# A change to a kernel

A Trainium2 kernel in raw Bass. Each change is traced through the code before it is run; then its result is given, and at the end why.

## The inputs

The reference program's inputs, by name, type and shape:

~~~text
L0_attn_x: float32 [1, 2048, 512]
L0_attn_Wq: float32 [512, 512]
L0_attn_Wk: float32 [128, 512]
L0_attn_Wv: float32 [128, 512]
L0_attn_Wo: float32 [512, 512]
L0_ffn_router_w: float32 [512, 64]
L0_ffn_router_bias: float32 [64]
L0_ffn_wg: float32 [64, 512, 128]
L0_ffn_wu: float32 [64, 512, 128]
L0_ffn_wd: float32 [64, 128, 512]
L0_ffn_swg: float32 [2, 512, 512]
L0_ffn_swu: float32 [2, 512, 512]
L0_ffn_swd: float32 [2, 512, 512]
L0_c: float32 [1, 512]
L0_wmod: float32 [512, 3072]
~~~

## The kernel

This version passes the check below. Parts that the changes do not touch are left out, as marked.

~~~python
from contextlib import ExitStack
import concourse.bass as bass
from concourse import mybir
F32 = mybir.dt.float32
BF16 = mybir.dt.bfloat16
I32 = mybir.dt.int32
U32 = mybir.dt.uint32
ALU = mybir.AluOpType
ACT = mybir.ActivationFunctionType
AX = mybir.AxisListType
P = 128
T, C = 2048, 512
NT = T // P
KC = C // P
HS, NH, NKV = 32, 16, 4
HPG = NH // NKV
SINK = 4
WT = 3
E, F, TOPK = 64, 128, 4
# ... lines 20 to 26 stand in the diff
GT = T // GROUPS
SCALE = HS ** -0.5
KW = WT * P
SW = KW + SINK
class Chain:
    def __init__(self, eng, sem, base=0):
        self.eng, self.sem, self.base, self.n = eng, sem, base, 0
    def step(self, ins):
        ins.then_inc(self.sem, 1)
        self.n += 1
    def last(self):
        self.eng.wait_ge(self.sem, self.base + self.n)
def wait(eng, sem, value):
    if not (isinstance(value, int) and value <= 0):
        eng.wait_ge(sem, value)
def hold(eng, g):
    eng.sem_inc(g["s_held"][eng.engine.name], 1)
def rsqrt(dve, ch, out, var, tmp):
# ... lines 45 to 50 left out
    for _ in range(3):
# ... lines 52 to 58 left out
        ch.step(dve.tensor_tensor(out, out, t, ALU.mult))
    ch.last()
RSQRT_STEPS = 15
def build_kernel(nc, x, Wq, Wk, Wv, Wo, router_w, router_bias, wg, wu, wd, swg, swu, swd, cvec, wmod, out):
    stack = ExitStack()
    with stack:
        def sb(name, shape, dt=F32, ctx=stack):
            return ctx.enter_context(nc.sbuf_tensor(name, shape, dt))
        def ps(name, shape, dt=F32, ctx=stack):
            return ctx.enter_context(nc.psum_tensor(name, shape, dt))
        def sem(name):
            return stack.enter_context(nc.semaphore(name))
        x_t = x.rearrange("b (t p) c -> p (b t) c", p=P)
# ... lines 72 to 78 stand in the diff
        ones = sb("ones", [P, P])
        ga_row = sb("ga_row", [P, C])
        gb_row = sb("gb_row", [P, C])
        cb1_row = sb("cb1_row", [P, C])
        sb_row = sb("sb_row", [P, C])
        LG = sb("LG", [P, NT, E])
# ... lines 85 to 101 stand in the diff
            WoT = A("WoT", [P, KC, C])
            V = A("V", [P, NT, P])
            Q4 = A("Q4", [P, NH, T], BF16)
            K4 = A("K4", [P, NKV, T], BF16)
            rw = A("rw", [P, KC, E])
            rbias = A("rbias", [P, E])
            QT = A("QT", [P, GROUPS, 2, NKV, GT], BF16)
            KT = A("KT", [P, GROUPS, 2, GT], BF16)
            with ExitStack() as pro:
# ... lines 111 to 118 stand in the diff
            routed_experts(nc, tail, sb, ps, sem, locals())
        with ExitStack() as tail:
            combine(nc, tail, sb, ps, sem, locals())
def prologue(nc, ctx, sb, ps, sem, g):
    X, V, Q4, K4, WoT = (g[k] for k in ("X", "V", "Q4", "K4", "WoT"))
    QT, KT = g["QT"], g["KT"]
    ident, ones = g["ident"], g["ones"]
    s_in = g["s_in"]
    B = lambda name, shape, dt=F32: sb(name, shape, dt, ctx)
# ... lines 128 to 146 left out
    s_c, s_sc, s_scb, s_mod, s_modc, s_wt, s_wtc, s_dve, s_xh, s_tr, s_hT, s_q, s_k, s_v, s_hi, s_lo, s_vc, s_ln = (
# ... lines 148 to 157 left out
    XQ = NT // 4
    def parts(dst, h, b, part):
        tok = bass.ds(h % (XQ // 2) * (2 * P) + b * P, P)
# ... lines 161 to 163 left out
    def sweep(eng, tile):
        for i in range(2):
            tile(0, i, i)
        with eng.Fori(1, NT // 2 - 1) as h:
            for b in range(2):
                tile(h, h * 2 + b, b)
        for i in range(NT - 2, NT):
            tile(NT // 2 - 1, i, i % 2)
# ... lines 172 to 197 left out
        def _(pool):
            pool.memset(ident[:], 0.0).then_inc(g["s_ident"], 1)
            pool.memset(ones[:], 1.0).then_inc(g["s_ident"], 1)
            pool.wait_ge(g["s_ident"], 2)
            pool.affine_select(out=ident[:], in_=ident[:], compare_op=ALU.not_equal, fill=1.0, base=0,
                               pattern=[[-1, P]], channel_multiplier=1).then_inc(g["s_ident"], 1)
# ... lines 204 to 364 left out
def stack_group(sp, g, q):
    tok = slice(q * T // GROUPS, (q + 1) * T // GROUPS)
    for j in range(HPG):
        for r in range(4):
            rows, dst = slice(j * HS, (j + 1) * HS), slice(r * HS, (r + 1) * HS)
            sp.dma_start(g["Q4"][dst, j::HPG, tok], g["QT"][rows, q, r // 2]).then_inc(g["s_stacked"][q], 16)
            sp.dma_start(g["K4"][dst, j, tok], g["KT"][rows, q, r % 2]).then_inc(g["s_stacked"][q], 16)
def attention(nc, ctx, sb, ps, sem, g):
    X, V, Q4, K4, WoT = (g[k] for k in ("X", "V", "Q4", "K4", "WoT"))
    ident, LG = g["ident"], g["LG"]
    B = lambda name, shape, dt=F32: sb(name, shape, dt, ctx)
# ... lines 376 to 384 left out
    yT, t1, xh, h2, h2t = (room[:, 2 * HPG * KW + i * C:2 * HPG * KW + (i + 1) * C] for i in range(5))
    yT, h2t = yT.rearrange("p (u n) -> p u n", u=NKV), h2t.rearrange("p (k n) -> p k n", k=KC)
    skP = B("skP", [P, 2, HPG * SINK])
    skT = B("skT", [HPG * SINK, P])
# ... lines 389 to 395 stand in the diff
    stats = B("stats2", [P, 6])
    mv = B("mv2", [P, 2])
    rstd = B("rstd2", [P, 1])
    rt = B("rt2", [P, 2])
    v8 = B("v8", [P, 8])
    i8 = B("i8", [P, 8], U32)
    lgb = B("lgb", [P, E])
    psS = [ps(f"psS{i}", [P, C], F32, ctx) for i in range(2)]
    psT = [ps(f"psTa{i}", [P, C], F32, ctx) for i in range(2)]
    psO = ps("psO", [P, C], F32, ctx)
    psA = ps("psA", [P, C], F32, ctx)
    psX = ps("psX", [P, C], F32, ctx)
# ... lines 408 to 419 left out
    def ahead(qt, n, by):
        qt, n = qt + (n + by) // NH, (n + by) % NH
        return None if isinstance(qt, int) and qt >= NT else (qt, n)
    def sweep(eng, slot):
        for qt in range(WT):
            for n in range(NH):
                slot(qt, n)
        with eng.Fori(WT, NT - 1) as qt:
            for n in range(NH):
                slot(qt, n)
        for qt in range(NT - 1, NT + 2):
            for n in range(NH):
# ... lines 432 to 442 stand in the diff
            stack_group(sp, g, GROUPS - 1)
            sp.wait_ge(s_vs, 1)
# ... lines 445 to 454 stand in the diff
                sp.dma_start(g["h2t_cols"][bass.ds(i, 1)].rearrange("a p k n -> p (a k) n"), h2t[:]).then_inc(s_h2tw, 16)
            sp.wait_ge(s_h2w, 16 * NT)
# ... lines 457 to 463 stand in the diff
            def keep(m, lo, n, base, step, mult):
                pool.affine_select(out=mask[:, m, lo:lo + n], in_=mask[:, m, lo:lo + n], compare_op=ALU.is_ge,
                                   fill=-NEG, base=base, pattern=[[step, n]], channel_multiplier=mult).then_inc(s_mask, 1)
            keep(0, 0, P, 0, -1, 1)
# ... lines 468 to 474 left out
            def slot(qt, n):
                j, u = n % HPG, n // HPG
                if n == 2 and tile_in(qt, 0):
# ... lines 478 to 480 left out
                    pool.tensor_copy(Vc[:, 0:w], V[:, bass.ds(qt - (w - 1), w)]).then_inc(s_vcur, 1)
# ... lines 482 to 489 left out
                if n == 8 and tile_in(qt, 1):
                    Xr = X[:, bass.ds(qt - 1, 1)].rearrange("p a c -> p (a c)")
                    wait(pool, s_res, qt)
                    pool.tensor_tensor(Xr, Xr, t1[:], ALU.add).then_inc(s_x1, 1)
                if n == 15 and tile_in(qt, 1):
                    wait(pool, s_xh, qt)
                    pool.tensor_tensor(xh[:], xh[:], g["cb1_row"][:], ALU.mult).then_inc(s_scaled, 1)
# ... lines 497 to 502 left out
        def _(pe):
            def scores(qt, n):
                W, k0, m, sinks = shape_of(qt)
# ... lines 506 to 620 left out
        def _(dve):
# ... lines 622 to 638 left out
            def step(ins):
                ins.then_inc(s_st, 1)
# ... lines 641 to 691 left out
                    dve.tensor_copy(g["EIDX"][:, bass.ds(qt - 2, 1)].rearrange("p a c -> p (a c)"), i8[:])
            def slot(qt, n):
# ... lines 694 to 697 left out
                if j == 0 and tile_in(qt, back):
# ... lines 699 to 702 left out
                    dve.reciprocal(rden[:, v % 2], den[:, b:b + HPG]).then_inc(s_rden, 1)
# ... lines 704 to 707 left out
                if j == 0 and tile_in(qt, back):
                    wait(dve, s_rden, G + 1)
                    dve.tensor_copy(RB[:, v % 2], rden[:, v % 2].unsqueeze(2).broadcast_to([P, HPG, HS])).then_inc(s_rb, 1)
# ... lines 711 to 715 left out
                if j == 3 and tile_in(qt, back):
# ... lines 717 to 719 left out
                    dve.tensor_tensor(yT[:, v, :], yU[:, v % 2, :], psO[:, P:2 * P], ALU.mult).then_inc(s_y, 1)
                if n == 6 and tile_in(qt, 1):
                    wait(dve, s_part, qt * U)
                    wait(dve, s_x1, qt - 1)
                    dve.tensor_tensor(t1[:], psA[:], g["ga_row"][:], ALU.mult).then_inc(s_res, 1)
                if tile_in(qt, 1):
                    norm_steps(qt, n)
                if tile_in(qt, 2):
                    top_steps(qt, n)
            dve.wait_ge(s_mask, 8)
            dve.wait_ge(g["s_in"][9], 16)
# ... lines 731 to 741 stand in the diff
    OH = B("OH", [P, NT, TOPK, E])
    PR = B("PR", [P, NT, TOPK, E])
    M = B("M", [P, NT, E])
    MP = B("MP", [P, NT + 1, E])
    R = B("R", [P, NT, E])
    cnt_i = B("cnt_i", [P, E], I32)
    tiles = B("tiles", [P, E])
    incl = B("incl", [P, E])
    base = B("base", [P, E])
    lk = B("lk", [P, NT, TOPK])
    mxk = B("mxk", [P, NT])
    sumk = B("sumk", [P, NT])
    posf = B("posf", [P, NT, TOPK])
# ... lines 755 to 914 stand in the diff
                    if i >= 2:
                        pe.wait_ge(s_hid, i - 1)
                    for k in range(KC):
                        ins = pe.matmul(bank[i % 2][:].rearrange("p (t n) -> p t n", t=GT),
# ... lines 919 to 928 stand in the diff
                    if i >= 2:
                        pe.wait_ge(s_add, i - 1)
                    for c in range(NCH):
                        ins = pe.matmul(psY[i % 2][:], hid[:, c, t * P:(t + 1) * P], WD[:, c // HC, c % HC, :],
                                        start=(c == 0), stop=(c == NCH - 1))
# ... lines 934 to 946 stand in the diff
                for c in range(NCH):
                    i = n * NCH + c
# ... lines 949 to 954 stand in the diff
                    if i >= 2:
                        dve.wait_ge(s_t, i - 1)
# ... lines 957 to 962 stand in the diff
def routed_experts(nc, ctx, sb, ps, sem, g):
    B = lambda name, shape, dt=F32: sb(name, shape, dt, ctx)
    RING = 8
    ident = g["ident"]
    W = B("W", [P, RING, 2, KC, F])
    WD = B("rWD", [P, RING, C])
    XT = B("rX", [P, 2, C])
    xT = B("rxT", [P, 2, KC, P])
    sg = B("rsg", [P, 2, F])
    hid = B("rhid", [P, 2, F])
    hT = B("rhT", [P, 2, P])
    Y = B("rY", [P, 2, C])
    nothing = B("nothing", [P, C])
    psX = [ps(f"rpX{i}", [P, KC * P], F32, ctx) for i in range(2)]
    psGU = [ps(f"rpG{i}", [P, 2, F], F32, ctx) for i in range(2)]
    psH = ps("rpH", [P, P], F32, ctx)
    psY = [ps(f"rpY{i}", [P, C], F32, ctx) for i in range(2)]
# ... lines 980 to 986 stand in the diff
    wu_v = g["wu"].rearrange("e (p k) f -> e p (k f)", k=KC)
    MAXPAIRS, MINPAIRS = MAXT // 2, E // 2
    def sweep(eng, step, drain):
        pairs = eng.value_load(g["pairs"][0:1, 0:1], min_val=MINPAIRS, max_val=MAXPAIRS)
        for h in range(2):
            for b in range(2):
                step(h, b)
        with eng.Fori(2, MINPAIRS - 1) as h:
            for b in range(2):
                step(h, b)
        with eng.Fori(MINPAIRS - 1, MAXPAIRS) as h:
            with eng.If(h < pairs):
                for b in range(2):
                    step(h, b)
            with eng.If(h + 1 == pairs):
# ... lines 1002 to 1029 stand in the diff
                        landed(i, b - LAG)
                    else:
# ... lines 1032 to 1064 stand in the diff
                return pe.value_load(g["eid_row"][0:1, bass.ds(t, 1)], min_val=0, max_val=E - 1)
            def rows(h, t, b):
                pe.wait_ge(s_x[b], 16 * (h + 1))
                wait(pe, s_xt, t - 1)
                for k in range(KC):
                    ins = pe.transpose(psX[b][:, k * P:(k + 1) * P], XT[:, b, k::KC], ident[:])
                ins.then_inc(s_tr, 1)
            def gate_up(t, b, e):
                pe.wait_ge(s_wready, e + 1)
                pe.wait_ge(s_xt, t + 1)
                wait(pe, s_h, t - 1)
                slot = bass.ds(e % RING, 1)
# ... lines 1077 to 1080 left out
            def hidden(t, b):
                pe.wait_ge(s_h, t + 1)
                wait(pe, s_hc, t)
                pe.transpose(psH[:], hid[:, b], ident[:]).then_inc(s_ht, 1)
            def down(t, b, e):
                pe.wait_ge(s_hc, t + 1)
                wait(pe, s_y, t - 1)
                pe.matmul(psY[b][:], hT[:, b], WD[:, bass.ds(e % RING, 1)].rearrange("p a n -> p (a n)"),
                          start=True, stop=True).then_inc(s_down, 1)
            def step(h, b):
                t = h * 2 + b
                e1 = None if isinstance(h, int) and t == 0 else expert(t - 1)
                e2 = None if isinstance(h, int) and h == 0 else expert(t - 2)
                rows(h, t, b)
                if e2 is not None:
                    hidden(t - 2, b)
                if e1 is not None:
                    gate_up(t - 1, 1 - b, e1)
                if e2 is not None:
                    down(t - 2, b, e2)
            def drain(pairs):
                T2 = pairs * 2
                e1, e2 = expert(T2 - 1), expert(T2 - 2)
                hidden(T2 - 2, 0)
                gate_up(T2 - 1, 1, e1)
                down(T2 - 2, 0, e2)
                hidden(T2 - 1, 1)
                down(T2 - 1, 1, e1)
            sweep(pe, step, drain)
        @block.scalar
        def _(act):
            def rows(t, b):
                act.wait_ge(s_tr, t + 1)
                wait(act, s_gu, t - 1)
                act.activation(xT[:, b].rearrange("p k n -> p (k n)"), psX[b][:], ACT.Copy).then_inc(s_xt, 1)
            def silu(t, b):
# ... lines 1117 to 1129 stand in the diff
            def mult(t, b):
                dve.wait_ge(s_silu, t + 1)
                wait(dve, s_ht, t - 1)
                dve.tensor_tensor(hid[:, b], sg[:, b], psGU[b][:, 1, :], ALU.mult).then_inc(s_h, 1)
            def hidden(t, b):
                dve.wait_ge(s_ht, t + 1)
                wait(dve, s_down, t - 1)
                dve.tensor_copy(hT[:, b], psH[:]).then_inc(s_hc, 1)
            def output(h, t, b):
                dve.wait_ge(s_down, t + 1)
                wait(dve, s_yo[b], 16 * (h - 1))
                dve.tensor_tensor(Y[:, b], psY[b][:], g["gb_row"][:], ALU.mult).then_inc(s_y, 1)
            def step(h, b):
                t = h * 2 + b
                if not (isinstance(h, int) and h == 0):
                    hidden(t - 2, b)
                if not (isinstance(h, int) and t == 0):
                    mult(t - 1, 1 - b)
                if not (isinstance(h, int) and h == 0):
                    output(h, t - 2, b)
            def drain(pairs):
                T2 = pairs * 2
                hidden(T2 - 2, 0)
                mult(T2 - 1, 1)
                output(pairs, T2 - 2, 0)
                hidden(T2 - 1, 1)
                output(pairs, T2 - 1, 1)
            sweep(dve, step, drain)
def combine(nc, ctx, sb, ps, sem, g):
    X, GATE, POSI = (g[k] for k in ("X", "GATE", "POSI"))
    B = lambda name, shape, dt=F32: sb(name, shape, dt, ctx)
# ... lines 1161 to 1164 left out
    with nc.Block() as block:
        @block.gpsimd
        def _(pool):
            for t in range(NT):
                b = t % NB
                wait(pool, s_sum, t - NB + 1)
                for k in range(TOPK):
                    pool.indirect_dma_start(out=YR[:, b, k, :], out_offset=None, in_=g["slot_y"],
                                            in_offset=bass.IndirectOffsetOnAxis(ap=POSI[:, t, k:k + 1], axis=0)).then_inc(s_rows[b], 16)
        @block.vector
        def _(dve):
            ch = Chain(dve, s_c)
            for t in range(NT):
                b = t % NB
                dve.wait_ge(s_rows[b], 16 * TOPK * (t // NB + 1))
                for k in range(TOPK):
                    if k:
                        ch.last()
                    ins = dve.scalar_tensor_tensor(out=X[:, t], in0=YR[:, b, k, :], scalar=GATE[:, t, k:k + 1],
                                                   in1=X[:, t], op0=ALU.mult, op1=ALU.add)
                    if k < TOPK - 1:
                        ch.step(ins)
                ins.then_inc(s_sum, 1)
        @block.sync
        def _(sp):
            for t in range(NT):
                sp.wait_ge(s_sum, t + 1)
                sp.dma_start(g["out_t"][:, t], X[:, t]).then_inc(s_out, 16)
            sp.wait_ge(s_out, 16 * NT)
# ... lines 1194 to 1207 left out
    for i, (shape, dtype) in enumerate(_OUTS):
# ... lines 1209 to 1214 left out
~~~

## The check

Each version is built for the chip and then run in the instruction-level simulator with its race detector on. The run must end, and the outputs must be finite and agree with the reference within bounds. A version can fail by a data race, a semaphore race, a deadlock, NaN or inf, wrong values, a read of memory that it has not written, or a refusal by the build. The simulator fills memory that was never written with NaN and refuses most reads of bytes that still belong to an earlier tile.

## Change 1, to the kernel above

~~~diff
--- before.py
+++ after.py
@@ -20,7 +20,7 @@
 SH, HC = 2, 4
 MAXT = 128
 SLOTS = MAXT * P
-AHEAD_SLOTS = 2 * P
+AHEAD_TILES = 2
 EPS = 1e-5
 NEG = -1e30
 GROUPS = 4
@@ -72,7 +72,6 @@
         out_t = out.rearrange("b (t p) c -> p (b t) c", p=P)
         h2_rows = nc.dram_tensor("h2_rows", [NT, P, C], F32, kind="Internal").ap()
         h2t_cols = nc.dram_tensor("h2t_cols", [NT, P, KC, P], F32, kind="Internal").ap()
-        slot_x = nc.dram_tensor("slot_x", [SLOTS + AHEAD_SLOTS, C], F32, kind="Internal").ap()
         slot_y = nc.dram_tensor("slot_y", [SLOTS, C], F32, kind="Internal").ap()
         X = sb("X", [P, NT, C])
         ident = sb("ident", [P, P])
@@ -85,17 +84,16 @@
         EIDX = sb("EIDX", [P, NT, 8])
         GATE = sb("GATE", [P, NT, TOPK])
         POSI = sb("POSI", [P, NT, TOPK], I32)
+        TOKI = sb("TOKI", [P, MAXT + AHEAD_TILES], I32)
         tile_expert = nc.dram_tensor("tile_expert", [1, P], I32, kind="Internal").ap()
         eid_row = sb("eid_row", [1, P], I32)
         end_row = sb("end_row", [1, E], I32)
         pairs = sb("pairs", [1, 1], I32)
         s_tile_expert = sem("s_tile_expert")
-        s_held = {"DVE": sem("s_held_dve"), "Pool": sem("s_held_pool")}
+        s_held = {name: sem("s_held_" + name) for name in ("DVE", "Pool", "SP", "Activation")}
         s_ident = sem("s_ident")
         s_in = [sem(f"s_in{i}") for i in range(10)]
-        s_zero = sem("s_zero")
         s_stacked = [sem(f"s_stacked{i}") for i in range(GROUPS)]
-        s_slots_zeroed = sem("s_slots_zeroed")
         attn = ExitStack()
         with attn:
             A = lambda name, shape, dt=F32: sb(name, shape, dt, attn)
@@ -111,8 +109,6 @@
                 prologue(nc, pro, sb, ps, sem, locals())
             with ExitStack() as mid:
                 attention(nc, mid, sb, ps, sem, locals())
-        with ExitStack() as tail:
-            dispatch(nc, tail, sb, ps, sem, locals())
         with ExitStack() as tail:
             shared_experts(nc, tail, sb, ps, sem, locals())
         with ExitStack() as tail:
@@ -389,7 +385,6 @@
     Vs = B("Vs", [HPG * SINK, NKV, P])
     Vc = B("Vc", [P, WT, P])
     RB = B("RB", [P, 2, HPG, HS])
-    zeros = g["KT"][:].rearrange("p q r n -> p (q r n)").bitcast(F32)[:, 0:2 * C]
     rden = B("rden", [P, 2, HPG])
     s_rden = sem("a_rden")
     yU = B("yU", [P, 2, P])
@@ -432,11 +427,6 @@
                 slot(qt, n)
     def tile_in(qt, back):
         return not isinstance(qt, int) or 0 <= qt - back < NT
-    slots = g["slot_x"].rearrange("(n p r) c -> n p (r c)", p=P, r=2)
-    PIECES = SLOTS // (2 * P * NT)
-    def zero_rows(sp, i):
-        for m in range(PIECES if not isinstance(i, int) else (slots.shape[0] - PIECES * NT)):
-            sp.dma_start(slots[bass.ds(i * PIECES + m, 1)].rearrange("a p n -> (a p) n"), zeros).then_inc(g["s_slots_zeroed"], 16)
     with nc.Block() as block:
         @block.sync
         def _(sp):
@@ -445,10 +435,7 @@
             for j in range(HPG):
                 sp.dma_start(Vs[j * SINK:(j + 1) * SINK, :, j * HS:(j + 1) * HS],
                              V[0:SINK, 0, :].rearrange("p (g d) -> p g d", g=NKV)).then_inc(s_vs, 16)
-            sp.wait_ge(g["s_zero"], 1)
-            zero_rows(sp, NT)
             with sp.Fori(0, NT) as i:
-                zero_rows(sp, i)
                 sp.wait_ge(s_h2, i + 1)
                 sp.dma_start(g["h2_rows"][bass.ds(i, 1)].rearrange("a p c -> p (a c)"), h2[:]).then_inc(s_h2w, 16)
                 sp.wait_ge(s_h2c, i + 1)
@@ -457,7 +444,6 @@
             sp.wait_ge(s_h2tw, 16 * NT)
         @block.gpsimd
         def _(pool):
-            pool.memset(zeros, 0.0).then_inc(g["s_zero"], 1)
             pool.memset(Vs[:], 0.0).then_inc(s_vs, 1)
             pool.memset(mask[:], 0.0).then_inc(s_mask, 1)
             pool.wait_ge(s_mask, 1)
@@ -731,11 +717,28 @@
             for n in range(M_AHEAD):
                 masked(0, n)
             sweep(dve, slot)
-def dispatch(nc, ctx, sb, ps, sem, g):
-    LG, EIDX, GATE, POSI = (g[k] for k in ("LG", "EIDX", "GATE", "POSI"))
+def shared_experts(nc, ctx, sb, ps, sem, g):
+    X, LG, EIDX, GATE, POSI = (g[k] for k in ("X", "LG", "EIDX", "GATE", "POSI"))
     B = lambda name, shape, dt=F32: sb(name, shape, dt, ctx)
-    iota_i = B("iota_i", [P, E], I32)
-    iota_e = B("iota_e", [P, E])
+    GT = 4
+    NG = NT // GT
+    NCH = SH * HC
+    STEPS = NG * NCH
+    WG = B("WG", [P, SH, KC, HC * P])
+    WU = B("WU", [P, SH, KC, HC * P])
+    WD = B("WD", [P, SH, HC, C])
+    HT = B("HT", [P, 2, GT, KC, P])
+    sg = B("sg", [P, 2, C])
+    hid = B("hid", [P, NCH, C])
+    tmp = B("tmp", [P, 2, C])
+    psG = [ps(f"psG{i}", [P, C], F32, ctx) for i in range(2)]
+    psU = [ps(f"psU{i}", [P, C], F32, ctx) for i in range(2)]
+    psY = [ps(f"psY{i}", [P, C], F32, ctx) for i in range(2)]
+    s_w = [sem(f"h_w{i}") for i in range(3)]
+    s_ht = [sem(f"h_ht{i}") for i in range(2)]
+    s_gate, s_up, s_silu, s_hid, s_down, s_add, s_t = (sem("h_" + n) for n in ("gate", "up", "silu", "hid", "down", "add", "t"))
+    iota_i = B("iota_i", [P, P], I32)
+    iota_e = B("iota_e", [P, P])
     iota_pi = B("iota_pi", [P, 1], I32)
     iota_p = B("iota_p", [P, 1])
     before = B("before", [P, P])
@@ -755,160 +758,36 @@
     eid_f = B("eid_f", [P, 1])
     eid_i = B("eid_i", [P, 1], I32)
     cmp_e = B("cmp_e", [P, E])
-    HR = B("HR", [P, 2, C])
-    psR = [ps(f"psR{i}", [P, NT // 2, E], F32, ctx) for i in range(2)]
-    psC = ps("psC", [P, E], F32, ctx)
-    s_iota, s_bef, s_cnt, s_rank, s_d, s_lk, s_ek, s_eid, s_slots = (
-        sem("d_" + n) for n in ("iota", "bef", "cnt", "rank", "d", "lk", "ek", "eid", "slots"))
-    s_row = [sem(f"d_row{i}") for i in range(2)]
-    s_sent = [sem(f"d_sent{i}") for i in range(2)]
-    with nc.Block() as block:
-        @block.gpsimd
-        def _(pool):
-            pool.iota(iota_i[:], pattern=[[1, E]], base=0, channel_multiplier=0).then_inc(s_iota, 1)
-            pool.iota(iota_pi[:], pattern=[[0, 1]], base=0, channel_multiplier=1).then_inc(s_iota, 1)
-            pool.memset(before[:], 1.0).then_inc(s_bef, 1)
-            pool.wait_ge(s_bef, 1)
-            pool.affine_select(out=before[:], in_=before[:], compare_op=ALU.is_ge, fill=0.0, base=-1,
-                               pattern=[[1, P]], channel_multiplier=-1).then_inc(s_bef, 1)
-            pool.wait_ge(g["s_slots_zeroed"], 16 * ((SLOTS + AHEAD_SLOTS) // (2 * P)))
-            pool.wait_ge(s_slots, 1)
-            for t in range(NT):
-                b = t % 2
-                pool.wait_ge(s_row[b], 16 * (t // 2 + 1))
-                for k in range(TOPK):
-                    pool.indirect_dma_start(out=g["slot_x"], out_offset=bass.IndirectOffsetOnAxis(ap=POSI[:, t, k:k + 1], axis=0),
-                                            in_=HR[:, b, :], in_offset=None).then_inc(s_sent[b], 16)
-            for b in range(2):
-                pool.wait_ge(s_sent[b], 16 * TOPK * (NT // 2))
-        @block.sync
-        def _(sp):
-            for t in range(NT):
-                b = t % 2
-                if t >= 2:
-                    sp.wait_ge(s_sent[b], 16 * TOPK * (t // 2))
-                sp.dma_start(HR[:, b, :], g["h2_rows"][t]).then_inc(s_row[b], 16)
-        @block.scalar
-        def _(act):
-            act.wait_ge(s_lk, 1)
-            act.activation(lk[:], lk[:], ACT.Exp).then_inc(s_ek, 1)
-            act.wait_ge(s_eid, 1)
-            act.dma_start(g["tile_expert"].rearrange("a p -> p a"), eid_i[:]).then_inc(g["s_tile_expert"], 16)
-            act.wait_ge(g["s_tile_expert"], 16)
-            act.dma_start(g["eid_row"][:], g["tile_expert"]).then_inc(g["s_tile_expert"], 16)
-            act.wait_ge(g["s_tile_expert"], 32)
-        @block.tensor
-        def _(pe):
-            pe.wait_ge(s_cnt, 1)
-            pe.wait_ge(s_bef, 2)
-            pe.matmul(psC[:], g["ones"][:], MP[:, NT, :], start=True, stop=True).then_inc(s_rank, 1)
-            for h in range(2):
-                t = slice(h * NT // 2, (h + 1) * NT // 2)
-                pe.matmul(psR[h][:], before[:], M[:, t, :], start=True, stop=False)
-                pe.matmul(psR[h][:], g["ones"][:], MP[:, t, :], start=False, stop=True).then_inc(s_rank, 1)
-        @block.vector
-        def _(dve):
-            ch = Chain(dve, s_d)
-            dve.wait_ge(s_iota, 2)
-            ch.step(dve.tensor_copy(iota_e[:], iota_i[:]))
-            ch.step(dve.tensor_copy(iota_p[:], iota_pi[:]))
-            ch.step(dve.memset(MP[:, 0, :], 0.0))
-            ch.last()
-            for k in range(TOPK):
-                ch.step(dve.tensor_tensor(OH[:, :, k, :], iota_e[:].unsqueeze(1).broadcast_to([P, NT, E]),
-                                          EIDX[:, :, k:k + 1].broadcast_to([P, NT, E]), ALU.is_equal))
-            ch.last()
-            ch.step(dve.tensor_tensor(M[:], OH[:, :, 0, :], OH[:, :, 1, :], ALU.add))
-            for k in range(2, TOPK):
-                ch.last()
-                ch.step(dve.tensor_tensor(M[:], M[:], OH[:, :, k, :], ALU.add))
-            for t in range(NT):
-                ch.last()
-                ins = dve.tensor_tensor(MP[:, t + 1, :], MP[:, t, :], M[:, t, :], ALU.add)
-                if t < NT - 1:
-                    ch.step(ins)
-            ins.then_inc(s_cnt, 1)
-            for k in range(TOPK):
-                ch.step(dve.tensor_tensor(PR[:, :, k, :], OH[:, :, k, :], LG[:], ALU.mult))
-            ch.last()
-            ch.step(dve.tensor_reduce(lk[:], PR[:], AX.X, ALU.add))
-            ch.last()
-            ch.step(dve.tensor_reduce(mxk[:], lk[:], AX.X, ALU.max))
-            ch.last()
-            dve.tensor_tensor(lk[:], lk[:], mxk[:].unsqueeze(2).broadcast_to([P, NT, TOPK]), ALU.subtract).then_inc(s_lk, 1)
-            dve.wait_ge(s_ek, 1)
-            ch.step(dve.tensor_reduce(sumk[:], lk[:], AX.X, ALU.add))
-            ch.last()
-            ch.step(dve.reciprocal(sumk[:], sumk[:]))
-            ch.last()
-            ch.step(dve.tensor_tensor(GATE[:], lk[:], sumk[:].unsqueeze(2).broadcast_to([P, NT, TOPK]), ALU.mult))
-            dve.wait_ge(s_rank, 1)
-            ch.step(dve.tensor_scalar(cnt_i[:], psC[:], 1.0, float(P - 1), ALU.max, ALU.add))
-            ch.last()
-            ch.step(dve.tensor_scalar(cnt_i[:], cnt_i[:], 7, None, ALU.arith_shift_right))
-            ch.last()
-            ch.step(dve.tensor_copy(tiles[:], cnt_i[:]))
-            ch.step(dve.memset(base[:], 1.0))
-            ch.last()
-            ch.step(dve.tensor_tensor_scan(incl[:], base[:], tiles[:], 0.0, ALU.mult, ALU.add))
-            ch.last()
-            ch.step(dve.tensor_tensor(base[:], incl[:], tiles[:], ALU.subtract))
-            ch.step(dve.tensor_copy(g["end_row"][:], incl[0:1, :]))
-            ch.step(dve.tensor_scalar(g["pairs"][:], incl[0:1, E - 1:E], 1.0, None, ALU.add))
-            ch.last()
-            ch.step(dve.tensor_scalar(g["pairs"][:], g["pairs"][:], 1, None, ALU.arith_shift_right))
-            ch.step(dve.tensor_scalar(cmp_e[:], incl[:], iota_p[:], None, ALU.is_le))
-            ch.last()
-            ch.step(dve.tensor_reduce(eid_f[:], cmp_e[:], AX.X, ALU.add))
-            ch.step(dve.tensor_scalar(base[:], base[:], float(P), None, ALU.mult))
-            ch.last()
-            dve.tensor_scalar(eid_i[:], eid_f[:], float(E - 1), None, ALU.min).then_inc(s_eid, 1)
-            for h in range(2):
-                dve.wait_ge(s_rank, 2 + h)
-                t = slice(h * NT // 2, (h + 1) * NT // 2)
-                ch.step(dve.tensor_tensor(R[:, t, :], psR[h][:], base[:].unsqueeze(1).broadcast_to([P, NT // 2, E]), ALU.add))
-            ch.last()
-            for k in range(TOPK):
-                ch.step(dve.tensor_tensor(PR[:, :, k, :], OH[:, :, k, :], R[:], ALU.mult))
-            ch.last()
-            ch.step(dve.tensor_reduce(posf[:], PR[:], AX.X, ALU.add))
-            ch.last()
-            dve.tensor_copy(POSI[:], posf[:]).then_inc(s_slots, 1)
-def shared_experts(nc, ctx, sb, ps, sem, g):
-    X = g["X"]
-    B = lambda name, shape, dt=F32: sb(name, shape, dt, ctx)
-    GT = 4
-    NG = NT // GT
-    WG = B("WG", [P, 2, KC, SH * HC * P // 2])
-    WU = B("WU", [P, 2, KC, SH * HC * P // 2])
-    WD = B("WD", [P, SH, HC, C])
-    HT = B("HT", [P, 2, GT, KC, P])
-    sg = B("sg", [P, 2, C])
-    hid = B("hid", [P, SH * HC, C])
-    tmp = B("tmp", [P, 2, C])
-    psG = [ps(f"psG{i}", [P, C], F32, ctx) for i in range(2)]
-    psU = [ps(f"psU{i}", [P, C], F32, ctx) for i in range(2)]
-    psY = [ps(f"psY{i}", [P, C], F32, ctx) for i in range(2)]
-    s_w = [sem(f"h_w{i}") for i in range(3)]
-    s_ht = [sem(f"h_ht{i}") for i in range(2)]
-    s_gate, s_up, s_silu, s_hid, s_down, s_add, s_t = (sem("h_" + n) for n in ("gate", "up", "silu", "hid", "down", "add", "t"))
-    NCH = SH * HC
+    slot_i = B("slot_i", [P, 2, NT, TOPK], I32)
+    slot_f = B("slot_f", [P, 2, NT, TOPK])
+    place = B("place", [P, 2, TOPK, P], BF16)
+    where = B("where", [P, 2, TOPK, P])
+    token = B("token", [P, 2, 2, TOPK, P], BF16)
+    psR = [ps(f"psR{i}", [P, C], F32, ctx) for i in range(2)]
+    s_iota, s_bef, s_cnt, s_rank, s_d, s_lk, s_ek, s_eid, s_seen, s_place, s_table, s_toks = (
+        sem("d_" + n) for n in ("iota", "bef", "cnt", "rank", "d", "lk", "ek", "eid", "seen", "place", "table", "toks"))
+    COUNT_AT, RANK_AT, TABLE_AT = 5, 8, 16
     with nc.Block() as block:
         @block.sync
         def _(sp):
             sp.dma_start(WG[:], g["swg"].rearrange("s (p k) h -> p s k h", k=KC)).then_inc(s_w[0], 16)
             sp.dma_start(WU[:], g["swu"].rearrange("s (p k) h -> p s k h", k=KC)).then_inc(s_w[1], 16)
-            sp.dma_start(WD[:], g["swd"].rearrange("s (c p) n -> p s c n", p=P)).then_inc(s_w[2], 16)
             for n in range(NG):
                 if n >= 2:
                     sp.wait_ge(s_up, NCH * (n - 1))
                 for t in range(GT):
                     sp.dma_start(HT[:, n % 2, t], g["h2t_cols"][n * GT + t]).then_inc(s_ht[n % 2], 16)
+                if n == 0:
+                    sp.dma_start(WD[:], g["swd"].rearrange("s (c p) n -> p s c n", p=P)).then_inc(s_w[2], 16)
+            sp.wait_ge(s_eid, 1)
+            sp.dma_start(g["tile_expert"].rearrange("a p -> p a"), eid_i[:]).then_inc(g["s_tile_expert"], 16)
+            sp.wait_ge(g["s_tile_expert"], 16)
+            sp.dma_start(g["eid_row"][:], g["tile_expert"]).then_inc(g["s_tile_expert"], 16)
+            sp.wait_ge(g["s_tile_expert"], 32)
         @block.tensor
         def _(pe):
             pe.wait_ge(s_w[0], 16)
             pe.wait_ge(s_w[1], 16)
-            pe.wait_ge(s_w[2], 16)
             def up(n, c):
                 i = n * NCH + c
                 for w, bank, done in ((WG, psG, s_gate), (WU, psU, s_up)):
@@ -919,10 +798,38 @@
                                         w[:, c // HC, k, (c % HC) * P:(c % HC + 1) * P],
                                         HT[:, n % 2, :, k, :], start=(k == 0), stop=(k == KC - 1))
                     ins.then_inc(done, 1)
+            def dispatch_step(m):
+                if m == COUNT_AT:
+                    pe.wait_ge(s_cnt, 1)
+                    pe.wait_ge(s_bef, 2)
+                    pe.matmul(psR[0][:, 0:E], g["ones"][:], MP[:, NT, :], start=True, stop=True).then_inc(s_rank, 1)
+                if m == RANK_AT:
+                    for h in (1, 0):
+                        if h == 0:
+                            pe.wait_ge(s_seen, 1)
+                        t = slice(h * NT // 2, (h + 1) * NT // 2)
+                        bank = psR[h][:].rearrange("p (t e) -> p t e", e=E)
+                        pe.matmul(bank, before[:], M[:, t, :], start=True, stop=False)
+                        pe.matmul(bank, g["ones"][:], MP[:, t, :], start=False, stop=True).then_inc(s_rank, 1)
+                if m > TABLE_AT:
+                    t = m - TABLE_AT - 1
+                    if t == 0:
+                        pe.wait_ge(s_seen, 2)
+                    pe.wait_ge(s_place, t + 1)
+                    for k in range(TOPK):
+                        for half in range(2):
+                            ins = pe.matmul(psR[1][:, 0:P], place[:, t % 2, k], token[:, t % 2, half, k],
+                                            start=(t + k + half == 0), stop=(t == NT - 1 and k == TOPK - 1 and half == 1))
+                    ins.then_inc(s_table, 1)
             for n in range(NG):
                 pe.wait_ge(s_ht[n % 2], 16 * GT * (n // 2 + 1))
                 for c in range(NCH):
                     up(n, c)
+                    dispatch_step(n * NCH + c)
+                if n == NG - 1:
+                    dispatch_step(STEPS)
+                if n == 0:
+                    pe.wait_ge(s_w[2], 16)
                 pe.wait_ge(s_hid, NCH * (n + 1))
                 for t in range(GT):
                     i = n * GT + t
@@ -934,13 +841,120 @@
                     ins.then_inc(s_down, 1)
         @block.scalar
         def _(act):
-            for i in range(NG * NCH):
+            for i in range(STEPS):
                 act.wait_ge(s_gate, i + 1)
                 if i >= 2:
                     act.wait_ge(s_hid, i - 1)
                 act.activation(sg[:, i % 2], psG[i % 2][:], ACT.Silu).then_inc(s_silu, 1)
+                if i == RANK_AT:
+                    act.wait_ge(s_lk, 1)
+                    act.activation(lk[:], lk[:], ACT.Exp).then_inc(s_ek, 1)
         @block.vector
         def _(dve):
+            ch = Chain(dve, s_d)
+            def dispatch_step(m):
+                if m == 0:
+                    dve.wait_ge(s_iota, 2)
+                    ch.step(dve.tensor_copy(iota_e[:], iota_i[:]))
+                    ch.step(dve.tensor_copy(iota_p[:], iota_pi[:]))
+                    ch.step(dve.memset(MP[:, 0, :], 0.0))
+                    ch.last()
+                if m < 2:
+                    for k in (2 * m, 2 * m + 1):
+                        ch.step(dve.tensor_tensor(OH[:, :, k, :], iota_e[:, 0:E].unsqueeze(1).broadcast_to([P, NT, E]),
+                                                  EIDX[:, :, k:k + 1].broadcast_to([P, NT, E]), ALU.is_equal))
+                if m == 2:
+                    ch.last()
+                    ch.step(dve.tensor_tensor(M[:], OH[:, :, 0, :], OH[:, :, 1, :], ALU.add))
+                    for k in range(2, TOPK):
+                        ch.last()
+                        ch.step(dve.tensor_tensor(M[:], M[:], OH[:, :, k, :], ALU.add))
+                if m == 3:
+                    for t in range(NT):
+                        ch.last()
+                        ins = dve.tensor_tensor(MP[:, t + 1, :], MP[:, t, :], M[:, t, :], ALU.add)
+                        if t < NT - 1:
+                            ch.step(ins)
+                    ins.then_inc(s_cnt, 1)
+                if 4 <= m < 6:
+                    for k in (2 * (m - 4), 2 * (m - 4) + 1):
+                        ch.step(dve.tensor_tensor(PR[:, :, k, :], OH[:, :, k, :], LG[:], ALU.mult))
+                if m == 6:
+                    ch.last()
+                    ch.step(dve.tensor_reduce(lk[:], PR[:], AX.X, ALU.add))
+                if m == 7:
+                    ch.last()
+                    ch.step(dve.tensor_reduce(mxk[:], lk[:], AX.X, ALU.max))
+                    ch.last()
+                    dve.tensor_tensor(lk[:], lk[:], mxk[:].unsqueeze(2).broadcast_to([P, NT, TOPK]), ALU.subtract).then_inc(s_lk, 1)
+                if m == 9:
+                    dve.wait_ge(s_ek, 1)
+                    ch.step(dve.tensor_reduce(sumk[:], lk[:], AX.X, ALU.add))
+                    ch.last()
+                    ch.step(dve.reciprocal(sumk[:], sumk[:]))
+                    ch.last()
+                    ch.step(dve.tensor_tensor(GATE[:], lk[:], sumk[:].unsqueeze(2).broadcast_to([P, NT, TOPK]), ALU.mult))
+                if m == 8:
+                    dve.wait_ge(s_rank, 1)
+                    dve.tensor_scalar(cnt_i[:], psR[0][:, 0:E], 1.0, float(P - 1), ALU.max, ALU.add).then_inc(s_seen, 1)
+                    dve.wait_ge(s_seen, 1)
+                    ch.step(dve.tensor_scalar(cnt_i[:], cnt_i[:], 7, None, ALU.arith_shift_right))
+                    ch.last()
+                    ch.step(dve.tensor_copy(tiles[:], cnt_i[:]))
+                    ch.step(dve.memset(base[:], 1.0))
+                    ch.last()
+                    ch.step(dve.tensor_tensor_scan(incl[:], base[:], tiles[:], 0.0, ALU.mult, ALU.add))
+                    ch.last()
+                    ch.step(dve.tensor_tensor(base[:], incl[:], tiles[:], ALU.subtract))
+                    ch.step(dve.tensor_copy(g["end_row"][:], incl[0:1, :]))
+                    ch.step(dve.tensor_scalar(g["pairs"][:], incl[0:1, E - 1:E], 1.0, None, ALU.add))
+                    ch.last()
+                    ch.step(dve.tensor_scalar(g["pairs"][:], g["pairs"][:], 1, None, ALU.arith_shift_right))
+                if m == 10:
+                    ch.step(dve.tensor_scalar(cmp_e[:], incl[:], iota_p[:], None, ALU.is_le))
+                    ch.last()
+                    ch.step(dve.tensor_reduce(eid_f[:], cmp_e[:], AX.X, ALU.add))
+                    ch.step(dve.tensor_scalar(base[:], base[:], float(P), None, ALU.mult))
+                    ch.last()
+                    dve.tensor_scalar(eid_i[:], eid_f[:], float(E - 1), None, ALU.min).then_inc(s_eid, 1)
+                if m == 11:
+                    dve.wait_ge(s_rank, 3)
+                    for h in range(2):
+                        t = slice(h * NT // 2, (h + 1) * NT // 2)
+                        ins = dve.tensor_tensor(R[:, t, :], psR[h][:].rearrange("p (t e) -> p t e", e=E),
+                                                base[:].unsqueeze(1).broadcast_to([P, NT // 2, E]), ALU.add)
+                        if h == 0:
+                            ch.step(ins)
+                    ins.then_inc(s_seen, 1)
+                    dve.wait_ge(s_seen, 2)
+                if 12 <= m < 14:
+                    ch.last()
+                    for k in (2 * (m - 12), 2 * (m - 12) + 1):
+                        ch.step(dve.tensor_tensor(PR[:, :, k, :], OH[:, :, k, :], R[:], ALU.mult))
+                if m == 14:
+                    ch.last()
+                    ch.step(dve.tensor_reduce(posf[:], PR[:], AX.X, ALU.add))
+                if m == 15:
+                    ch.last()
+                    ch.step(dve.tensor_copy(POSI[:], posf[:]))
+                    ch.last()
+                    ch.step(dve.tensor_scalar(slot_i[:, 0], POSI[:], 7, None, ALU.arith_shift_right))
+                    ch.step(dve.tensor_scalar(slot_i[:, 1], POSI[:], P - 1, None, ALU.bitwise_and))
+                    ch.last()
+                    ch.step(dve.tensor_copy(slot_f[:], slot_i[:]))
+                if m >= TABLE_AT:
+                    t = m - TABLE_AT
+                    ch.last()
+                    if t >= 2:
+                        dve.wait_ge(s_table, t - 1)
+                    columns = iota_e[:].unsqueeze(1).broadcast_to([P, TOPK, P])
+                    dve.tensor_tensor(place[:, t % 2], columns,
+                                      slot_f[:, 1, t, :].unsqueeze(2).broadcast_to([P, TOPK, P]), ALU.is_equal)
+                    ch.step(dve.tensor_tensor(where[:, t % 2], columns,
+                                              slot_f[:, 0, t, :].unsqueeze(2).broadcast_to([P, TOPK, P]), ALU.is_equal))
+                    ch.last()
+                    ch.step(dve.tensor_scalar(token[:, t % 2, 0], where[:, t % 2], iota_p[:], None, ALU.mult))
+                    dve.tensor_scalar(token[:, t % 2, 1], where[:, t % 2], float(t * P), None, ALU.mult).then_inc(s_place, 1)
             for n in range(NG):
                 if n:
                     dve.wait_ge(s_down, GT * n)
@@ -949,6 +963,11 @@
                     dve.wait_ge(s_silu, i + 1)
                     dve.wait_ge(s_up, i + 1)
                     dve.tensor_tensor(hid[:, c], sg[:, i % 2], psU[i % 2][:], ALU.mult).then_inc(s_hid, 1)
+                    dispatch_step(i)
+                if n == NG - 1:
+                    dve.memset(g["TOKI"][:, MAXT:], 0).then_inc(s_toks, 1)
+                    dve.wait_ge(s_table, NT)
+                    dve.tensor_copy(g["TOKI"][:, 0:MAXT], psR[1][:, 0:P]).then_inc(s_toks, 1)
                 for t in range(GT):
                     i = n * GT + t
                     dve.wait_ge(s_down, i + 1)
@@ -957,6 +976,12 @@
                     dve.tensor_tensor(tmp[:, i % 2], psY[i % 2][:], g["gb_row"][:], ALU.mult).then_inc(s_add, 1)
         @block.gpsimd
         def _(pool):
+            pool.iota(iota_i[:], pattern=[[1, P]], base=0, channel_multiplier=0).then_inc(s_iota, 1)
+            pool.iota(iota_pi[:], pattern=[[0, 1]], base=0, channel_multiplier=1).then_inc(s_iota, 1)
+            pool.memset(before[:], 1.0).then_inc(s_bef, 1)
+            pool.wait_ge(s_bef, 1)
+            pool.affine_select(out=before[:], in_=before[:], compare_op=ALU.is_ge, fill=0.0, base=-1,
+                               pattern=[[1, P]], channel_multiplier=-1).then_inc(s_bef, 1)
             for i in range(NT):
                 pool.wait_ge(s_add, i + 1)
                 pool.tensor_tensor(X[:, i], X[:, i], tmp[:, i % 2], ALU.add).then_inc(s_t, 1)
@@ -980,7 +1005,9 @@
     s_w = [sem(f"r_w{i}") for i in range(RING)]
     s_x = [sem(f"r_x{i}") for i in range(2)]
     s_yo = [sem(f"r_yo{i}") for i in range(2)]
-    s_nothing = sem("r_nothing")
+    ends = B("ends", [1, RING], I32)
+    tok = B("tok", [P, 2], I32)
+    s_nothing, s_ends, s_tok, s_empty = (sem("r_" + n) for n in ("nothing", "ends", "tok", "empty"))
     s_wready, s_tr, s_xt, s_gu, s_silu, s_h, s_ht, s_hc, s_down, s_y = (
         sem("r_" + n) for n in ("wready", "tr", "xt", "gu", "silu", "h", "ht", "hc", "down", "y"))
     wg_v = g["wg"].rearrange("e (p k) f -> e p (k f)", k=KC)
@@ -1002,28 +1029,28 @@
                 drain(h + 1)
         return pairs
     with nc.Block() as block:
-        @block.gpsimd
-        def _(pool):
+        @block.sync
+        def _(sp):
             def load(i, b):
                 e = i * RING + b
                 if not (isinstance(i, int) and i == 0):
-                    end = pool.value_load(g["end_row"][0:1, bass.ds(e - RING, 1)], min_val=1, max_val=MAXT)
-                    pool.wait_ge(s_down, end)
-                    hold(pool, g)
+                    sp.wait_ge(s_down, sp.value_load(ends[0:1, b:b + 1], min_val=1, max_val=MAXT))
                 one = bass.ds(e, 1)
-                pool.dma_start(W[:, b, 0].rearrange("p k f -> p (k f)"), wg_v[one].rearrange("a p n -> (a p) n")).then_inc(s_w[b], 16)
-                pool.dma_start(W[:, b, 1].rearrange("p k f -> p (k f)"), wu_v[one].rearrange("a p n -> (a p) n")).then_inc(s_w[b], 16)
-                pool.dma_start(WD[:, b], g["wd"][one].rearrange("a p n -> (a p) n")).then_inc(s_w[b], 16)
+                sp.dma_start(W[:, b, 0].rearrange("p k f -> p (k f)"), wg_v[one].rearrange("a p n -> (a p) n")).then_inc(s_w[b], 16)
+                sp.dma_start(W[:, b, 1].rearrange("p k f -> p (k f)"), wu_v[one].rearrange("a p n -> (a p) n")).then_inc(s_w[b], 16)
+                sp.dma_start(WD[:, b], g["wd"][one].rearrange("a p n -> (a p) n")).then_inc(s_w[b], 16)
             def landed(i, b):
-                pool.wait_ge(s_w[b], 48 * (i + 1))
-                pool.sem_inc(s_wready, 1)
-            pool.memset(nothing[:], 0.0).then_inc(s_nothing, 1)
+                sp.wait_ge(s_w[b], 48 * (i + 1))
+                sp.sem_inc(s_wready, 1)
             LAG = RING // 2
             for b in range(RING):
                 load(0, b)
                 if b >= LAG:
                     landed(0, b - LAG)
-            with pool.Fori(1, E // RING) as i:
+            with sp.Fori(1, E // RING) as i:
+                sp.dma_start(ends[:], g["end_row"][0:1, bass.ds((i - 1) * RING, RING)]).then_inc(s_ends, 16)
+                sp.wait_ge(s_ends, 16 * i)
+                hold(sp, g)
                 for b in range(RING):
                     load(i, b)
                     if b >= LAG:
@@ -1032,33 +1059,35 @@
                         landed(i - 1, b + RING - LAG)
             for b in range(RING - LAG, RING):
                 landed(E // RING - 1, b)
-        @block.sync
-        def _(sp):
-            def load(t, b):
-                wait(sp, s_tr, t - 1)
-                sp.dma_start(XT[:, b], g["slot_x"][bass.ds(t * P, P), :]).then_inc(s_x[b], 16)
-            def store(t, b):
-                sp.wait_ge(s_y, t + 1)
-                sp.dma_start(g["slot_y"][bass.ds(t * P, P), :], Y[:, b]).then_inc(s_yo[b], 16)
-            def step(h, b):
-                t = h * 2 + b
-                load(t + 2, b)
-                if not (isinstance(h, int) and h == 0):
-                    store(t - 2, b)
-            def drain(pairs):
-                for b in range(2):
-                    sp.wait_ge(s_x[b], pairs * 16 + 16)
-                    store(pairs * 2 - 2 + b, b)
+            pairs = sp.value_load(g["pairs"][0:1, 0:1], min_val=MINPAIRS, max_val=MAXPAIRS)
             sp.wait_ge(s_nothing, 1)
-            for b in range(2):
-                load(b, b)
-            pairs = sweep(sp, step, drain)
             with sp.Fori(MINPAIRS, MAXPAIRS) as h:
                 with sp.If(h >= pairs):
                     for b in range(2):
-                        sp.dma_start(g["slot_y"][bass.ds((h * 2 + b) * P, P), :], nothing[:]).then_inc(s_yo[b], 16)
+                        sp.dma_start(g["slot_y"][bass.ds((h * 2 + b) * P, P), :], nothing[:]).then_inc(s_empty, 16)
+                with sp.If(h < pairs):
+                    sp.sem_inc(s_empty, 32)
+            sp.wait_ge(s_empty, (MAXPAIRS - MINPAIRS) * 32)
+        @block.gpsimd
+        def _(pool):
+            def gather(h, t, b):
+                wait(pool, s_tr, t - 1)
+                hold(pool, g)
+                pool.tensor_copy(tok[:, b:b + 1], g["TOKI"][:, bass.ds(t, 1)]).then_inc(s_tok, 1)
+                pool.wait_ge(s_tok, t + 1)
+                hold(pool, g)
+                pool.indirect_dma_start(out=XT[:, b], out_offset=None, in_=g["h2_rows"].rearrange("t p c -> (t p) c"),
+                                        in_offset=bass.IndirectOffsetOnAxis(ap=tok[:, b:b + 1], axis=0)).then_inc(s_x[b], 16)
+            def step(h, b):
+                gather(h + 1, h * 2 + b + 2, b)
+            def drain(pairs):
+                for b in range(2):
+                    pool.wait_ge(s_x[b], pairs * 16 + 16)
+                    hold(pool, g)
+            pool.memset(nothing[:], 0.0).then_inc(s_nothing, 1)
             for b in range(2):
-                sp.wait_ge(s_yo[b], MAXPAIRS * 16)
+                gather(0, b, b)
+            sweep(pool, step, drain)
         @block.tensor
         def _(pe):
             def expert(t):
@@ -1117,13 +1146,25 @@
                 act.wait_ge(s_gu, t + 1)
                 wait(act, s_h, t - 1)
                 act.activation(sg[:, b], psGU[b][:, 0, :], ACT.Silu).then_inc(s_silu, 1)
+            def store(t, b):
+                act.wait_ge(s_y, t + 1)
+                act.dma_start(g["slot_y"][bass.ds(t * P, P), :], Y[:, b]).then_inc(s_yo[b], 16)
             def step(h, b):
                 t = h * 2 + b
                 rows(t, b)
+                if not (isinstance(h, int) and (h == 0 or t == 2)):
+                    store(t - 3, 1 - b)
                 if not (isinstance(h, int) and t == 0):
                     silu(t - 1, 1 - b)
             def drain(pairs):
-                silu(pairs * 2 - 1, 1)
+                T2 = pairs * 2
+                store(T2 - 3, 1)
+                silu(T2 - 1, 1)
+                for b in range(2):
+                    store(T2 - 2 + b, b)
+                for b in range(2):
+                    act.wait_ge(s_yo[b], pairs * 16)
+                    hold(act, g)
             sweep(act, step, drain)
         @block.vector
         def _(dve):
~~~

### Trace

1. Hunks in order.
 - `AHEAD_SLOTS` becomes `AHEAD_TILES = 2`.
 - DRAM `slot_x` goes; SBUF `TOKI [P, 130]` I32 comes.
 - `s_held` gains SP and Activation; `s_zero` and `s_slots_zeroed` go.
 - The `dispatch` call goes.
 - Attention loses `zeros`, `zero_rows`, the Pool memset and its wait.
 - `shared_experts` takes in the dispatch buffers, `slot_i`, `slot_f`, `place`, `where`, `token`, two `psR` banks, and `dispatch_step` on PE and DVE.
 - SP loads WD later and sends `tile_expert`; ACT does Exp at step 8; Pool does the iotas.
 - `routed_experts`: weight loads move to SP through `ends`, gathers go to Pool through `tok`, stores go to ACT, and the empty rows use `s_empty`.

2. Removed waits. `g["s_zero"]` and `g["s_slots_zeroed"]` lose every printed increment and every printed wait together. `slot_x` has no printed reader left, because XT now comes from `h2_rows`. Attention still ends with `sp.wait_ge(s_h2w, 16 * NT)`, so those rows are in DRAM before its block ends.

3. Space in shared_experts, in bytes per partition.
 - Persistent: X 32768, ident and ones 1024, four rows 8192, LG 4096, the rest about 2300; about 48400.
 - Shared buffers: WG, WU, WD, HT, hid at 16384 each, sg and tmp 8192; 90112.
 - Dispatch: OH and PR 32768, M/MP/R 12544, place 2048, where 4096, token 4096, small ones about 4500; about 60000.
 - The sum is about 198600, or 194 KiB, against about 208 KiB. PSUM is psG, psU, psY, psR, two banks each: exactly 8. During attention only TOKI's 520 bytes are added; that total cannot be formed from the printed lines.

4. Can PE and DVE deadlock in the interleaving? NG=4, NCH=8, STEPS=32. PE runs `up(i)` and then `dispatch_step(i)`; DVE runs mult(i) and then its step.
 - PE at 5 waits `s_cnt` 1, from DVE step 3, which needs only up(3).
 - PE at 8 issues the h=1 rank, then waits `s_seen` 1. DVE step 8 needs `s_rank` 1 from step 5 and mult(8), whose up(8) is already issued.
 - ACT at 8 issues silu(8) before it waits `s_lk`, which DVE raises at step 7. DVE step 9 then finds `s_ek`.
 - DVE step 11 waits `s_rank` 3, all from PE step 8.
 - PE at 17 waits `s_place` 1, from DVE step 16. DVE step 18 (t=2) waits `s_table` 1, issued before up(18).
 - Last: DVE step 31 gives `s_place` 16; PE `dispatch_step(STEPS)` takes t=15 before its `s_hid` wait; DVE then waits `s_table` 16.

 Every wait looks back, so no cycle exists.

5. Are the two psR banks reused too early? The count goes to psR[0]. DVE reads it with `.then_inc(s_seen, 1)`, and the h=0 rank starts after `pe.wait_ge(s_seen, 1)`. psR[1] gets the h=1 rank meanwhile, in another bank. Step 11 reads both, and its last instruction raises `s_seen` to 2. The table matmul into psR[1] waits for 2. The start flag fires only at t+k+half = 0, which clears the whole bank's bits as the Trainium skill's PSUM page describes; no other group is open there. All 128 columns are written, so `TOKI[:, 0:MAXT]` reads no stale rank.

6. Table hazards. `place` carries no increment of its own. It is followed on the same engine by `where`, a `ch.last()`, and the token instruction that raises `s_place`. The VectorE queue is strict FIFO by the tensor-engine page, and `ch.last()` has already waited for the later `where`. `where` is covered by that wait before either token write. Overwriting place/token slot t%2 waits `s_table` t-1, which means table t-2 has finished. `where` slot t%2 was last read before `s_place` t-1, which precedes that `s_table`.

7. Values. `place` is 0/1; the token halves are p up to 127 and t*128 up to 1920, all exact in bf16. Each (slot, tile) receives at most one token; the fp32 sum is t*128+p, matching the `(t p)` row of `h2_rows`. Empty slots give token 0, a finite row whose result no POSI names. POSI stays below 16384, so its float form is exact, and the shift by 7 and the mask 127 split it. `bitwise_and` runs int32 to int32 with an integer scalar, as the existing shift does.

8. DVE chain gaps. The psC read is now counted by `s_seen` and waited at once. R's second half is waited through `s_seen` 2, and its first half through `ch.last()` at step 12. GATE, POSI and slot_f are each preceded by `ch.last()`. `eid_i` raises `s_eid`; SP waits for it after the four HT groups, none of which depends on it. WD is waited by PE (`s_w[2]`) before the first down.

9. Pool gather. t=0 and 1 run unwaited. Step (h,b) gathers t=2h+b+2 after `s_tr` t-1, so rows(t-2) has read XT[b]; that transpose followed `s_x`, so the earlier indirect DMA had also finished with `tok[:, b]`. The copy is waited with `s_tok` t+1 before the DMA. With pairs = 64 the last t is 129, inside the 130 columns; columns 128 and 129 are set by the memset. Drain waits `pairs * 16 + 16`, which matches pairs+1 gathers per slot.

10. ACT stores. h=0 stores nothing; t=2 nothing; t=3 store(0,0); t=4 store(1,1); middle t store(t-3,1-b). The last step stores T2-4, and drain stores T2-3, T2-2, T2-1. Each slot gets pairs stores, matching `pairs * 16`. Could store(t-3) block silu(t-1) in a ring? Its output comes at DVE step t-1 and needs silu(t-2), issued at ACT step t-1, and PE's down(t-3), issued before rows(t), on which ACT has already waited. DVE output(t-2) needs store(t-4), issued at ACT step t-1. In drain, output(T2-1) needs store(T2-3), which comes first. No ring. Only one store per slot is in flight at each `s_yo` wait.

11. SP weights. Iteration i copies `end_row[(i-1)*8 : i*8]` into `ends`, waits 16*i, holds, then loads entry b: index e-8, as before. At load(1,0) experts 0 to 3 have landed; finishing expert 0 needs at most gate_up of expert 1. At load(i,b), experts through e-5 have landed, while e-8 and e-7 suffice. `ends` is rewritten only after all eight reads on the same sequencer.

12. Is `s_empty` exact? 32 iterations each add 32, by two DMAs of 16 or by `sem_inc(s_empty, 32)`: 1024, the waited total. Because it is the whole total, no subset can meet it. The empty rows start at 2*pairs, disjoint from ACT's rows; both writers are waited before combine. Mixing DMA and engine increments already occurs on `s_vs`.

13. Weighing. No fault was found. The riskiest new access is the DVE copy of psR[1] into TOKI and its use as gather indices; `dve.wait_ge(s_table, NT)` and the 130-column size close it. What remains uncertain is attention's unprinted space total and the SP and Activation keys that `hold` looks up. The forecast is a pass.

Verdict before the run: it passes the check (chance of passing: 80 in 100).

### Result

The version passed the check.

## Why change 1 passed

A near version read memory that it had not written, or went out of bounds:

~~~text
RuntimeError: Attempt to read data for sbuf tensor done (id: 101) accessed memory that's potentially conflicting with
  - sg (line 66, 
~~~

From that version to this one:

~~~diff
--- before.py
+++ after.py
@@ -91,5 +91,5 @@
         pairs = sb("pairs", [1, 1], I32)
         s_tile_expert = sem("s_tile_expert")
-        s_held = {"DVE": sem("s_held_dve"), "Pool": sem("s_held_pool")}
+        s_held = {name: sem("s_held_" + name) for name in ("DVE", "Pool", "SP", "Activation")}
         s_ident = sem("s_ident")
         s_in = [sem(f"s_in{i}") for i in range(10)]
@@ -999,5 +999,4 @@
     Y = B("rY", [P, 2, C])
     nothing = B("nothing", [P, C])
-    done = B("done", [1, 1])
     psX = [ps(f"rpX{i}", [P, KC * P], F32, ctx) for i in range(2)]
     psGU = [ps(f"rpG{i}", [P, 2, F], F32, ctx) for i in range(2)]
@@ -1052,4 +1051,5 @@
                 sp.dma_start(ends[:], g["end_row"][0:1, bass.ds((i - 1) * RING, RING)]).then_inc(s_ends, 16)
                 sp.wait_ge(s_ends, 16 * i)
+                hold(sp, g)
                 for b in range(RING):
                     load(i, b)
@@ -1060,4 +1060,13 @@
             for b in range(RING - LAG, RING):
                 landed(E // RING - 1, b)
+            pairs = sp.value_load(g["pairs"][0:1, 0:1], min_val=MINPAIRS, max_val=MAXPAIRS)
+            sp.wait_ge(s_nothing, 1)
+            with sp.Fori(MINPAIRS, MAXPAIRS) as h:
+                with sp.If(h >= pairs):
+                    for b in range(2):
+                        sp.dma_start(g["slot_y"][bass.ds((h * 2 + b) * P, P), :], nothing[:]).then_inc(s_empty, 16)
+                with sp.If(h < pairs):
+                    sp.sem_inc(s_empty, 32)
+            sp.wait_ge(s_empty, (MAXPAIRS - MINPAIRS) * 32)
         @block.gpsimd
         def _(pool):
@@ -1079,13 +1088,5 @@
             for b in range(2):
                 gather(0, b, b)
-            pairs = sweep(pool, step, drain)
-            pool.wait_ge(s_nothing, 1)
-            with pool.Fori(MINPAIRS, MAXPAIRS) as h:
-                with pool.If(h >= pairs):
-                    for b in range(2):
-                        pool.dma_start(g["slot_y"][bass.ds((h * 2 + b) * P, P), :], nothing[:]).then_inc(s_empty, 16)
-                with pool.If(h < pairs):
-                    pool.sem_inc(s_empty, 32)
-            pool.wait_ge(s_empty, (MAXPAIRS - MINPAIRS) * 32)
+            sweep(pool, step, drain)
         @block.tensor
         def _(pe):
@@ -1164,5 +1165,5 @@
                 for b in range(2):
                     act.wait_ge(s_yo[b], pairs * 16)
-                    act.activation(done[:], done[:], ACT.Copy)
+                    hold(act, g)
             sweep(act, step, drain)
         @block.vector
~~~

The easiest place to break is the last wait in ACT's `drain`, `act.wait_ge(s_yo[b], pairs * 16)`, and the instruction that follows it. In the near version that instruction was `act.activation(done[:], done[:], ACT.Copy)`, on `done = B("done", [1, 1])`. No line in the printed hunks writes `done` before the activation reads it, so the bytes still counted as an earlier tile's. The message says so: the read of `done` conflicts with `sg`. The name `sg` fits the buffer of `shared_experts`, since the one in `routed_experts` is named `rsg`.

The rule comes from the check and the message: most reads of bytes that still belong to an earlier tile are refused, and the read of `done` was one of them. It comes from no skill page.

Here the wait is followed by `hold(act, g)`, which runs `eng.sem_inc(g["s_held"][eng.engine.name], 1)`. That reads no tile, and `done` is gone. It also needs a semaphore under ACT's name, which the widened `s_held` with "SP" and "Activation" supplies; the old dictionary had only "DVE" and "Pool". Why a wait needs an instruction after it is not printed. The near version copied `done` onto itself and, in the printed lines, never used the result, so harm on a chip is unlikely; not run.

The trace in hindsight. The forecast was right. Steps 4 to 12 closed the waits, counts and table values, but none asked what the instruction after ACT's `s_yo` wait reads; step 13 only left open the keys that `hold` looks up.

Step 4 is false where it says "DVE step 11 waits `s_rank` 3, all from PE step 8". One increment comes from the count matmul at PE step 5 and two from the rank matmuls at step 8. The conclusion stands.

The pass settles both doubts of step 13 for the build and the simulator: attention's space total, whose lines are left out, and the SP and Activation keys.

To carry over. When a change adds an instruction only to follow a wait, check that it reads no tile without an earlier write in that scope, and that any semaphore it looks up by engine name exists for that engine.
